# A change to a kernel

A Trainium2 kernel in Tile. Each change is traced through the code before it is run; then its result is given, and at the end why.

## The inputs

The reference program's inputs, by name, type and shape:

~~~text
x: float32 [8, 512, 256]
cond_256: float32 [8, 64]
L0_cond_attn_gamma_w: float32 [256, 64]
L0_cond_attn_beta_w: float32 [256, 64]
L0_cond_W_q: float32 [256, 256]
L0_cond_W_k: float32 [256, 256]
L0_cond_W_v: float32 [256, 256]
L0_cond_W_o: float32 [256, 256]
L0_cond_attn_alpha_w: float32 [256, 64]
L0_cond_ffn_gamma_w: float32 [256, 64]
L0_cond_ffn_beta_w: float32 [256, 64]
L0_cond_gate_w: float32 [1024, 256]
L0_cond_hidden_w: float32 [1024, 256]
L0_cond_out_w: float32 [256, 1024]
L0_cond_out_b: float32 [256]
L0_cond_ffn_alpha_w: float32 [256, 64]
L1_cond_weight: float32 [256]
L1_cond_bias: float32 [256]
L1_cond_lin_w: float32 [256, 64]
L1_cond_lin_b: float32 [256]
~~~

## The kernel

This version passes the check below. Lines that stand in the diff are not repeated here, as marked.

~~~python
from contextlib import ExitStack
import numpy as np
import concourse.bacc as bacc
import concourse.bass as bass
import concourse.tile as tile
from concourse import mybir
from concourse._compat import with_exitstack
from concourse.bass_utils import run_bass_kernel_spmd
from concourse.masks import make_identity
F32 = mybir.dt.float32
F32R = mybir.dt.float32r
I32 = mybir.dt.int32
AF = mybir.ActivationFunctionType
ALU = mybir.AluOpType
AX = mybir.AxisListType
PSUM = bass.MemoryType.PSUM
P = 128
B, L, D = 8, 512, 256
H, DH = 16, 16
DP = 32
VB = 2 * DH + 2
DT = 64
DHID = 4 * D
NC = L // P
NCC = D // P
NF = DHID // P
NCH = 2 * B
L2 = L // 2
HS, KQ = 64, 59
EPS_RMS = 1e-6
EPS_LN = 1e-5
SCALE = 0.25
LEAD = 13
RAMP = 9
T_H = (0, 3, 0, 0, 3)
# ... lines 36 to 47 stand in the diff
    nc = tc.nc
    const = ctx.enter_context(tc.tile_pool(name="const", bufs=1))
    work = ctx.enter_context(tc.tile_pool(name="work", bufs=1))
    small = ctx.enter_context(tc.tile_pool(name="small", bufs=3))
    psum = ctx.enter_context(tc.tile_pool(name="psum", bufs=7, space=PSUM))
    avp = ctx.enter_context(tc.tile_pool(name="avp", bufs=1, space=PSUM))
    dram = ctx.enter_context(tc.tile_pool(name="dram", bufs=1, space=bass.MemoryType.DRAM))
    def bank(name):
        return psum.tile([P, L], F32, tag="bank", name=name)
    def raw_tile(shape, name):
        return work.tile(shape, F32, tag="hT", name=name, bufs=HTB)
    xn_of, x1_of, ob_of = {}, {}, []
    rows_dma, rows_done, pool_mark = [], [], []
    def load(dst, src):
        if pool_mark and not rows_done:
            with tc.issue_after(pool_mark[-1]):
                nc.gpsimd.dma_start(out=dst, in_=src)
        elif rows_dma:
            with tc.issue_after(rows_dma[-1]):
                nc.sync.dma_start(out=dst, in_=src)
        else:
            nc.sync.dma_start(out=dst, in_=src)
    def load_xn(b, half):
        src = a["x"][b].rearrange("(p c) d -> p c d", c=NC)[:, 2 * half : 2 * half + 2]
        if b < 2:
            if half == 0:
                tag, bufs = (("e", EB), ("x1", 2))[b]
                xn_of[b] = work.tile([P, NC, D], F32, tag=tag, name=f"xn{b}", bufs=bufs)
            dst = xn_of[b][:, 2 * half : 2 * half + 2]
        else:
            dst = xn_of[b] = work.tile([P, 2, D], F32, tag="xn", name=f"xn{b}_{half}")
        load(dst, src)
    def load_x1(b):
        x1_of[b] = work.tile([P, NC, D], F32, tag="x1", name=f"x1_{b}", bufs=2)
        load(x1_of[b], a["x"][b].rearrange("(p c) d -> p c d", c=NC))
    for half in range(2):
        load_xn(0, half)
    tT = const.tile([DT + 1, B], F32, name="tT")
    load(tT, a["tT"])
    conda = work.tile([DT + 1, 4 * D], F32, tag="e", name="conda", bufs=EB)
    load(conda, a["condw"][:, : 4 * D])
    wraw = {}
    def load_weight(n):
        wraw[n] = raw_tile([P, NCC, D], f"raw_{n}")
        load(wraw[n], a[n].rearrange("(c p) e -> p c e", p=P))
    for n in ("wq", "wk", "wv"):
        load_weight(n)
    gbT = const.tile([P, 4 * NCC, B], F32, name="gbT")
    NB = 4
    qk2 = [const.tile([P, 2, 2, L], F32R, name=f"qk2_{i}") for i in range(NB)]
    mhalf = const.tile([P, NC], F32, name="mhalf")
    nc.gpsimd.memset(mhalf, -0.5)
    ident = const.tile([P, P], F32, name="ident")
    make_identity(nc, ident)
    def clear_rows(i, engine):
        engine.memset(qk2[i][:, 0].bitcast(F32), 0.0)
        engine.memset(qk2[i][:, 1].bitcast(F32), 1.0)
    clear_rows(0, nc.vector)
    clear_rows(1, nc.gpsimd)
    identr = const.tile([P, P], F32R, name="identr")
    nc.vector.tensor_copy(identr, ident)
    vaug = [const.tile([P, NC * H // 2 * VB + 1], F32, name=f"vaug{i}") for i in range(2)]
    def split(hi, lo, src, hi_engine, lo_engine):
        if hi_engine is nc.scalar:
            nc.scalar.copy(hi, src)
        else:
            hi_engine.tensor_copy(hi, src)
        return lo_engine.tensor_tensor(lo, src, hi.bitcast(F32), ALU.subtract)
    def products(out, pairs):
        n = len(pairs)
        for i, (lh, ll, rh, rl) in enumerate(pairs):
# ... lines 119 to 124 stand in the diff
        if rows_dma:
            pool_mark.append(mark.ins)
        return y
    def squares(ss, src, n, split_squares=False):
        for c in range(n):
            sq = work.tile([P, D], F32, tag="sq", name="sq", bufs=1)
            x, s = src[:, c, :], ss[:, c : c + 1]
            if split_squares and c >= n // 2:
                sq = work.tile([P, D], F32, tag="xs", name="sq")
                nc.vector.scalar_tensor_tensor(sq, x, 1.0, x, ALU.mult, ALU.mult, accum_out=s)
            else:
                nc.scalar.activation(sq, x, AF.Square, accum_out=s)
    def rms_scale(ss, n, tag):
        v = small.tile([P, n], F32, tag=f"ms{tag}", name="ms")
        nc.vector.tensor_scalar(v, ss, 1.0 / D, EPS_RMS, ALU.mult, ALU.add)
        return rsqrt(v, n, tag)
    def normed(dst, src, n, tag, split_squares=False):
        ss = small.tile([P, n], F32, tag=f"ss{tag}", name="ss")
        squares(ss, src, n, split_squares)
        r = rms_scale(ss, n, tag)
        for c in range(n):
            nc.vector.tensor_scalar(dst[:, c, :], src[:, c, :], r[:, c : c + 1], None, ALU.mult)
    def transposed(xs, hi, lo, b, gb0, name, lo_engine):
        ps = bank(f"ps_t{name}").rearrange("p (k l) -> p k l", k=NCC)
        for cc in range(NCC):
            for c in range(2):
                nc.tensor.transpose(
                    ps[:, cc, c * P : (c + 1) * P], xs[:, c, cc * P : (cc + 1) * P], ident
                )
        for cc in range(NCC):
            gamma = gbT[:, gb0 + cc, b : b + 1]
            beta = gbT[:, gb0 + NCC + cc, b : b + 1]
            xf = work.tile([P, L2], F32, tag="xf", name="xf", bufs=3)
            nc.scalar.activation(xf, ps[:, cc], AF.Identity, bias=beta, scale=gamma)
            split(hi[:, cc], lo[:, cc], xf, nc.vector, lo_engine)
    w2p = {}
    def weight_parts(n, hi_engine, lo_engine):
        w2p[n] = tuple(const.tile([P, NCC, D], F32R, name=f"{n}_{i}") for i in "hl")
        return split(*w2p[n], wraw.pop(n), hi_engine, lo_engine)
    def conditions(k):
        ps = bank("ps_gb")
        n = 2 * NCC
        for i in range(k * n, (k + 1) * n):
            nc.tensor.matmul(
                ps[:, (i - k * n) * B : (i - k * n + 1) * B],
                lhsT=conda[:, i * P : (i + 1) * P],
                rhs=tT,
                start=True,
                stop=True,
            )
        nc.scalar.copy(
            gbT[:, k * n : (k + 1) * n].rearrange("p i b -> p (i b)"), ps[:, : n * B]
        )
    xT_of, stage, al_of = {}, {}, {}
    def parts_tile(name):
        return work.tile([P, 2, NCC, L], F32R, tag="T", name=name)
    r_rows = dram.tile([B, L], F32, name="r_rows")
    r_of = {}
    def prep_norm(b):
        if b < 2:
            normed(xn_of[b], xn_of[b], NC, "a", b == 0)
            return
        ss = small.tile([P, NC], F32, tag="ssa", name="ss")
        squares(ss[:, :2], xn_of[b], 2)
        load_xn(b, 1)
        squares(ss[:, 2:], xn_of[b], 2)
        r = rms_scale(ss, NC, "a")
        load(r_rows[b].rearrange("(p c) -> p c", c=NC), r)
        r_of[b] = work.tile([P, L], F32, tag="rb", name=f"rb{b}")
        load(r_of[b], r_rows[b].partition_broadcast(P))
    def prep_transpose(b, half):
        if half == 0:
            xT_of[b] = parts_tile(f"xT{b}")
        t = xT_of[b][:, :, :, half * L2 : (half + 1) * L2]
        if b < 2:
            xs = xn_of[b][:, 2 * half : 2 * half + 2]
            engine = nc.gpsimd if b else nc.vector
            transposed(xs, t[:, 0], t[:, 1], b, 0, f"a{b}_{half}", engine)
            return
        r = r_of[b].rearrange("p (l c) -> p c l", c=NC)[:, 2 * half : 2 * half + 2]
        for cc in range(NCC):
            gamma, beta = gbT[:, cc, b : b + 1], gbT[:, NCC + cc, b : b + 1]
            xf = work.tile([P, L2], F32, tag="xf", name="xf", bufs=3)
            nc.scalar.dma_start(out=xf, in_=a["xT"][b, half, cc])
            x2 = xf.rearrange("p (c l) -> p c l", c=2)
# ... lines 210 to 240 stand in the diff
        dst = qk2[g % NB].rearrange("(r f) i u l -> r f i u l", f=4)
        for u in us:
            rows = slice((2 * gp + u) * 2 * DH, (2 * gp + u + 1) * 2 * DH)
            for f, parts in enumerate((t[:, 1:3], t[:, 1::2], t[:, 0::2])):
                d = nc.sync.dma_start(
# ... lines 246 to 270 stand in the diff
    def unit(i):
        g, r = divmod(i, 8)
        return (g, r // 2, r % 2) if g else (g, r % 4, r // 4)
    nmax, nparts = {}, {}
    def max_unit(i):
        g, qc, u = unit(i)
        if i % 8 == 0:
            nmax[g] = small.tile([P, 2, 2, NC], F32, tag="nm", name=f"nm{i}", bufs=2)
        t = qk2[g % NB]
        for j in range(2):
            ps = bank(f"ps_m{i}_{j}")
            rows = slice(j * HS, j * HS + KQ)
            nc.tensor.matmul(
                ps,
                lhsT=t[rows, 0, u, qc * P : (qc + 1) * P],
                rhs=t[rows, 1, u, :],
                start=True,
                stop=True,
            )
            nc.vector.tensor_reduce(
                nmax[g][:, u, j, qc : qc + 1], ps, AX.X, ALU.max, negate=True
            )
        if i % 8 == 7 and g > 0:
            max_split(g)
    def max_split(g, us=slice(2)):
        if g not in nparts:
            nparts[g] = small.tile([P, 2, 2, 2, NC], F32R, tag="nhl", name=f"nhl{g}", bufs=2)
        t = nparts[g][:, us]
        return split(t[:, :, :, 0], t[:, :, :, 1], nmax[g][:, us], nc.vector, nc.vector)
    def max_rows(g, us=(0, 1)):
        if g >= GD:
            m = small.tile([P, 32], F32, tag="mt", name=f"mt{g}", bufs=2)
            nc.vector.transpose(m, nparts[g].rearrange("p u j t c -> p (u j t c)").bitcast(F32))
            src = dram.tile([8, NC, NC, 32], F32, tag="max", name=f"max{g}", bufs=4)
            nc.sync.dma_start(out=src.rearrange("r c q x -> q (r c) x"), in_=m)
            src = src.rearrange("(u j t) c q x -> j t u (c q x)", u=2, j=2)
            for j in range(2):
                r = j * HS + KQ
                d = nc.sync.dma_start(
                    out=qk2[g % NB][r : r + 5 : 4, 0].bitcast(F32), in_=src[j]
                )
            rows_dma.append(d.ins)
            return
        t = nparts[g][:, us[0] : us[-1] + 1].rearrange("p u j t c -> p (u j t) c")
        n = 4 * len(us)
        ps = bank(f"ps_mt{g}_{us[0]}").bitcast(F32R)[:n]
        for qc in range(NC):
            nc.tensor.transpose(
                ps[:, qc * P : (qc + 1) * P], t[:, :, qc], identr
            )
        m = work.tile([n, L], F32R, tag="mrow", name=f"mrow{g}_{us[0]}")
        nc.scalar.copy(m, ps.bitcast(F32))
        for i in range(2 * len(us)):
            u, j = us[i // 2], i % 2
            r = j * HS + KQ
            d = nc.sync.dma_start(
                out=qk2[g % NB][r : r + 5 : 4, 0, u, :].bitcast(F32),
                in_=m[2 * i : 2 * i + 2].bitcast(F32),
            )
        rows_dma.append(d.ins)
    es = {}
    def score_unit(i):
        g, kc, u = unit(i)
        t = qk2[g % NB]
        e = work.tile([P, 2, L], F32, tag="e", name=f"e{i}", bufs=EB)
        for j in range(2):
            ps = bank(f"ps_s{i}_{j}")
            rows = slice(j * HS, (j + 1) * HS)
            nc.tensor.matmul(
                ps,
                lhsT=t[rows, 1, u, kc * P : (kc + 1) * P],
                rhs=t[rows, 0, u, :],
                start=True,
                stop=True,
            )
            nc.scalar.activation(e[:, j, :], ps, AF.Exp, scale=SCALE)
        es[g, kc, u] = e
    avs, ovs, ods = {}, {}, {}
    def values(g, kc, us=(1, 0)):
        b, i = divmod(g, 4)
        if g not in avs:
            avs[g] = avp.tile([P, L], F32, tag="av", name=f"av{g}")
        for u in us:
            e = es.pop((g, kc, u))
            for j in (1, 0):
                h = 2 * u + j
                v = (kc * H // 2 + 2 * i + u) * VB + 3 * j
                nc.tensor.matmul(
                    avs[g][h * DP : (h + 1) * DP, :],
                    lhsT=vaug[b % 2][:, v : v + DP],
                    rhs=e[:, j, :],
                    start=(kc == 0),
                    stop=(kc == NC - 1),
                )
        if kc < NC - 1 or 1 not in us:
            return
        sb = work.tile([P, L], F32, tag="avsb", name=f"avsb{g}")
        nc.scalar.copy(sb, avs.pop(g))
        c, gp = divmod(i, 2)
# ... lines 370 to 433 stand in the diff
        nc.gpsimd.tensor_tensor(w2, rows[:, 0, :], rows[:, 0, :], ALU.mult)
# ... lines 435 to 443 stand in the diff
    def load_wgh(f):
        raw = raw_tile([P, 2, NCC, P], f"rawg{f}")
        load(raw, a["wgh"][f])
        split(wgh[0][:, f], wgh[1][:, f], raw, nc.scalar, nc.gpsimd)
    def load_wout(f):
        raw = raw_tile([P, 2, D], f"rawo{f}")
        load(raw, a["wout"][f : f + 2].rearrange("f p d -> p f d"))
        split(wout[0][:, f : f + 2], wout[1][:, f : f + 2], raw, nc.scalar, nc.gpsimd)
    alf, shf, abf, xs_of, fT, hTs, accs = {}, {}, {}, {}, {}, {}, {}
    cond_rows = dram.tile([B, 4 * D], F32, name="cond_rows")
    def load_condw():
        w = work.tile([DT + 1, 3 * D], F32, tag="x1", name="condw", bufs=2)
        load(w, a["condw"][:, 4 * D :])
        return w
    def condition_rows():
        al = work.tile([B, D], F32, tag="ala", name="rows_a")
        fr = work.tile([B, 3, D], F32, tag="fr", name="rows_f", bufs=2)
        for i, (dst, f) in enumerate(
            ((al, AF.Copy), (fr[:, 0, :], AF.Copy), (fr[:, 1, :], AF.Tanh))
        ):
            ps = bank(f"ps_c{i}")[:B, :D]
            nc.tensor.matmul(
                ps, lhsT=tT, rhs=w[:, i * D : (i + 1) * D], start=True, stop=True
            )
            nc.scalar.activation(dst, ps, f)
        sh = fr[:, 1, :]
        nc.gpsimd.tensor_tensor(sh, sh, rows[:B, 1, :], ALU.add)
        nc.gpsimd.tensor_tensor(sh, sh, rows[:B, 0, :], ALU.mult)
        nc.gpsimd.tensor_tensor(sh, sh, rows[:B, 1, :], ALU.add)
        nc.gpsimd.tensor_tensor(fr[:, 2, :], fr[:, 0, :], ob_of.pop(), ALU.mult)
        load(cond_rows[:, :D], al)
        load(cond_rows[:, D:], fr.rearrange("p i d -> p (i d)"))
    def ffn_rows(b):
        t = work.tile([P, 3, D], F32, tag="fr", name=f"fr{b}", bufs=2)
# ... lines 478 to 545 stand in the diff
            nc.vector.bn_stats(st[:, i, :], x2[:, i, :])
            nc.vector.bn_aggr(mv[:, i, :], st[:, i, :])
# ... lines 548 to 600 stand in the diff
        at(T_W + 2 * f, load_wgh, f)
# ... lines 602 to 608 stand in the diff
        nc.gpsimd.memset(t, 1.0)
    conditions(0)
    weight_parts("wk", nc.scalar, nc.gpsimd)
    last = weight_parts("wv", nc.scalar, nc.gpsimd)
    with tc.issue_after(last.ins):
        for i in (2, 3):
            clear_rows(i, nc.gpsimd)
# ... lines 616 to 633 stand in the diff
                    max_unit(i)
            else:
                max_unit(i)
            if i % 4 == 3:
                split0 = max_split(0, slice(i // 4, i // 4 + 1))
        for half in range(2):
# ... lines 640 to 658 stand in the diff
            if i % 2 == 1 and 11 <= i <= nu + 1:
# ... lines 660 to 665 stand in the diff
    l1 = {k[len("L1_cond_") :]: v for k, v in g.items() if k.startswith("L1_cond_")}
    tT = np.ones((DT + 1, B), np.float32)
    tT[:DT] = g["cond_256"].T
    condw = np.zeros((DT + 1, 7 * D), np.float32)
    names = ("attn_gamma_w", "attn_beta_w", "ffn_gamma_w", "ffn_beta_w", "attn_alpha_w", "ffn_alpha_w")
    for i, w in enumerate([l0[n] for n in names] + [l1["lin_w"]]):
        condw[:DT, i * D : (i + 1) * D] = w.T
# ... lines 673 to 682 stand in the diff
        "xT": xT,
        "tT": tT,
        "condw": condw,
        "wq": l0["W_q"].T,
# ... lines 687 to 693 stand in the diff
        "weight": l1["weight"],
# ... lines 695 to 701 stand in the diff
    }
    out = nc.dram_tensor("out", (B, L, D), F32, kind="ExternalOutput").ap()
    with tile.TileContext(nc, schedule_with_timeline_sim=True) as tc:
        block_kernel(tc, aps, out)
    r = run_bass_kernel_spmd(nc, [arrays], core_ids=[0])
    return r.results[0]["out"]
~~~

## The check

Each version is built for the chip and then run in the instruction-level simulator with its race detector on. The run must end, and the outputs must be finite and agree with the reference within bounds. A version can fail by a data race, a semaphore race, a deadlock, NaN or inf, wrong values, a read of memory that it has not written, or a refusal by the build. The simulator fills memory that was never written with NaN and refuses most reads of bytes that still belong to an earlier tile. Tile gives a tile its slot at its first write; tiles of one tag take their slots in the order in which the code first writes them, while other ready work may be reordered; a deadlock over slots is found when the kernel is built. The race detector takes semaphore waits and drains, with what follows from them, as order. Queue order serves between TensorE's matmuls and transposes, except in the row-tile case below; on another engine it does not order a compute instruction's write after an earlier compute instruction's read, whatever the distance. It also counts as data races, when nothing orders them, two engines on one PSUM bank and 32-partition quadrant, reads included; two matmuls from different row tiles of one tiling mode into one bank and quadrant; and two Pool instructions in which different Q7 cores both read or both write the same 16 partitions, the cores being counted from each operand's start partition. A wait on an engine's compute instruction covers its earlier compute instructions. Most reads of SBUF or PSUM bytes last written under another tensor's name are refused, padding included.

## Change 1, to the kernel above

~~~diff
--- before.py
+++ after.py
@@ -36,12 +36,15 @@
 HTB = 4
 EB = 5
 T_W = 7
-PREP = {1: (4, (8, 9), (14, 14, 23, 24), (10, 15), (14, 19, 28, 34)), 2: (-1, (12, 12), (15, 15, 22, 22), (14, 18), (16, 18, 30, 33)), 3: (-5, (11, 11), (14, 14, 24, 26), (19, 16), (15, 20, 31, 36))}
-OUT = {0: (4, 6, (7, 7), (10, 10)), 1: (3, 5, (6, 6), (9, 10))}
-FFN = {0: (22, (10, 10), (6, 8), (5, 4)), 1: (19, (10, 13), (5, 10), (7, 5)), 2: (23, (7, 8), (4, 5), (8, 5)), 3: (21, (5, 9), (4, 5), (7, 7))}
+PREP = {1: (4, (8, 9), (14, 24), 10, (14, 19, 28, 34)), 2: (-5, (11, 11), (14, 23), 18, (16, 20, 31, 36))}
+T_DEN = 3
+T_AO = 8
+T_FFN = 12
+FILL = 1450.0
 T_MR = 4
 T_MR0 = 5
 GD = 8
+AFTER = mybir.DependencyInfo(mybir.DependencyClass.Sync, mybir.DependencyReason.DATA)
 ORDERED = {mybir.EngineType.PE}
 @with_exitstack
 def block_kernel(ctx: ExitStack, tc: tile.TileContext, a: dict, out: bass.AP):
@@ -119,6 +122,43 @@
             nc.tensor.matmul(out, lhsT=lh, rhs=rh, start=(i == 0), stop=False)
             nc.tensor.matmul(out, lhsT=lh, rhs=rl, start=False, stop=False)
             nc.tensor.matmul(out, lhsT=ll, rhs=rh, start=False, stop=(i == n - 1))
+    def dual(banks, items):
+        n = len(items[0])
+        ends = []
+        def half(k, i, phase, r):
+            out, lhsT, rhs = items[k][i]
+            rows = slice(r * HS, (r + 1) * HS)
+            return nc.tensor.matmul(
+                out,
+                lhsT=lhsT[rows],
+                rhs=rhs[rows],
+                start=(phase == i == 0),
+                stop=(phase == 1 and i == n - 1),
+            )
+        for phase in range(2):
+            if phase:
+                yield None
+            for i in range(n):
+                def step(i=i, phase=phase):
+                    if i < n - 1:
+                        first = half(phase, i, phase, 0)
+                        half(1 - phase, i, phase, 1)
+                    else:
+                        half(1 - phase, i, phase, 1)
+                        ends.append(half(phase, i, phase, 0))
+                    if phase and i == 0:
+                        tc.add_manual_dep(
+                            first.ins, ends[0].ins.name, AFTER, reason="halves of the rows share a bank"
+                        )
+                yield step, items[0][i][2]
+    def full(banks, items):
+        for its in items:
+            for i, (out, lhsT, rhs) in enumerate(its):
+                def step(i=i, out=out, lhsT=lhsT, rhs=rhs, n=len(its)):
+                    nc.tensor.matmul(out, lhsT=lhsT, rhs=rhs, start=(i == 0), stop=(i == n - 1))
+                yield step, rhs
+    def three(out, lh, ll, rh, rl):
+        return [(out, lh, rh), (out, lh, rl), (out, ll, rh)]
     def rsqrt(v, n, tag):
         y = small.tile([P, n], F32, tag=f"y{tag}", name=f"y{tag}")
         mark = nc.gpsimd.tensor_tensor(y, v, mhalf[:, :n], ALU.pow)
@@ -210,31 +250,22 @@
             nc.vector.scalar_tensor_tensor(x2, x2, gamma, r, ALU.mult, ALU.mult)
             hi, lo = t[:, 0, cc], t[:, 1, cc]
             nc.scalar.activation(xf, xf, AF.Identity, bias=beta)
-            split(hi, lo, xf, nc.vector, nc.gpsimd)
-    qk_ps = {}
-    def prep_qk(n, i, l0=0, l1=L):
+            split(hi, lo, xf, nc.scalar, nc.gpsimd)
+    def prep_qk(n, mode):
         b, c = divmod(n, 2)
         x = xT_of[b]
-        wh, wl = w2p[("wq", "wk")[i]]
-        if l0 == 0:
-            qk_ps[n, i] = bank(f"ps_qk{n}_{i}")
-        ps = qk_ps[n, i][:, l0:l1]
-        products(
-            ps,
-            [
-                (
-                    wh[:, cc, c * P : (c + 1) * P],
-                    wl[:, cc, c * P : (c + 1) * P],
-                    x[:, 0, cc, l0:l1],
-                    x[:, 1, cc, l0:l1],
-                )
-                for cc in range(NCC)
-            ],
-        )
-        if i == 0 and l0 == 0:
-            stage[n] = work.tile([P, 4, L], F32R, tag="qks", name=f"qks{n}")
-        t = stage[n][:, :, l0:l1]
-        split(t[:, 1 + i], t[:, 3 * i], ps, nc.scalar, nc.vector)
+        ps = [bank(f"ps_qk{n}_{i}") for i in range(2)]
+        col = slice(c * P, (c + 1) * P)
+        items = []
+        for i in range(2):
+            wh, wl = w2p[("wq", "wk")[i]]
+            items.append([])
+            for cc in range(NCC):
+                items[i] += three(ps[i], wh[:, cc, col], wl[:, cc, col], x[:, 0, cc], x[:, 1, cc])
+        yield from mode(ps, items)
+        t = stage[n] = work.tile([P, 4, L], F32R, tag="qks", name=f"qks{n}")
+        for i in range(2):
+            split(t[:, 1 + i], t[:, 3 * i], ps[i], nc.scalar, nc.vector)
     def qk_rows(g, us=(0, 1)):
         n, gp = divmod(g, 2)
         t = stage[n]
@@ -246,25 +277,30 @@
                     out=dst[:, f, :, u, :].bitcast(F32), in_=parts[rows].bitcast(F32)
                 )
         rows_dma.append(d.ins)
-    def prep_v(b, half):
-        x = xT_of[b]
-        wh, wl = w2p["wv"]
-        ps = bank(f"ps_v{b}_{half}").rearrange("p (c d) -> p c d", d=D)
-        for i in range(2):
-            c = slice((2 * half + i) * P, (2 * half + i + 1) * P)
-            products(
-                ps[:, i, :],
-                [
-                    (x[:, 0, cc, c], x[:, 1, cc, c], wh[:, cc, :], wl[:, cc, :])
-                    for cc in range(NCC)
-                ],
-            )
+    def token_products(ps, x, w):
+        return [
+            [
+                item
+                for i in range(2)
+                for cc in range(NCC)
+                for c in (slice((2 * k + i) * P, (2 * k + i + 1) * P),)
+                for item in three(
+                    ps[k].rearrange("p (c d) -> p c d", d=D)[:, i],
+                    x[:, 0, cc, c], x[:, 1, cc, c], w[0][:, cc], w[1][:, cc],
+                )
+            ]
+            for k in range(2)
+        ]
+    def prep_v(b, mode):
+        ps = [bank(f"ps_v{b}_{k}") for k in range(2)]
+        yield from mode(ps, token_products(ps, xT_of[b], w2p["wv"]))
         n = NC * H // 2
         dst = vaug[b % 2][:, : n * VB].rearrange("p (g e) -> p g e", e=VB)
-        dst = dst[:, half * n // 2 : (half + 1) * n // 2]
-        src = ps.rearrange("p c (h j d) -> p (c h) j d", j=2, d=DH)
-        for j in range(2):
-            nc.scalar.copy(dst[:, :, 3 * j : 3 * j + 2 * DH - 1 : 2], src[:, :, j])
+        for k in range(2):
+            half = dst[:, k * n // 2 : (k + 1) * n // 2]
+            src = ps[k].rearrange("p (g j d) -> p g j d", j=2, d=DH)
+            for j in range(2):
+                nc.scalar.copy(half[:, :, 3 * j : 3 * j + 2 * DH - 1 : 2], src[:, :, j])
     def load_alpha(b):
         al_of[b] = work.tile([P, D], F32, tag="ala", name=f"ala{b}")
         load(al_of[b], cond_rows[b, :D].partition_broadcast(P))
@@ -370,64 +406,52 @@
         if gp == 0:
             ovs[b, c] = work.tile([P, L], F32, tag="ov", name=f"ov{b}_{c}", bufs=2)
         if i == 0:
-            ods[b] = work.tile([H, L], F32, tag="od", name=f"od{b}")
+            ods[b] = small.tile([P, 64], F32, tag="od", name=f"od{b}", bufs=2)
         nc.sync.dma_start(out=ovs[b, c][gp * HS : (gp + 1) * HS, :], in_=sb[0::2, :])
         for j in range(2):
-            r = 4 * i + j
             first = (1, DP + 29)[j]
-            nc.sync.dma_start(out=ods[b][r : r + 3 : 2, :], in_=sb[first :: 2 * DP, :])
-    rhl, rrow, o_of = {}, {}, {}
+            for u in range(2):
+                r = (4 * i + 2 * u + j) * 8
+                nc.sync.dma_start(
+                    out=ods[b][r : r + 8, :],
+                    in_=sb[first + 2 * DP * u : first + 2 * DP * u + 1, :].rearrange("a (k l) -> a k l", k=8),
+                )
+    o_of, den_of = {}, {}
+    den_rows = dram.tile([B, H, L], F32, name="den_rows")
     def denominators(b):
-        od = ods.pop(b)
-        ps = bank(f"ps_d{b}")[:, : NC * H]
-        for c in range(NC):
-            nc.tensor.transpose(
-                ps[:, c * H : (c + 1) * H], od[:, c * P : (c + 1) * P], ident[:H, :H]
-            )
-        r = small.tile([P, NC, H], F32, tag="rec", name="rec", bufs=1)
-        nc.vector.reciprocal(r, ps.rearrange("p (c h) -> p c h", h=H))
-        t = small.tile([P, NC, 2, H], F32R, tag="rhl", name="rhl", bufs=1)
-        split(t[:, :, 0], t[:, :, 1], r, nc.vector, nc.vector)
-        rhl[b] = t
-    def denominator_rows(b):
-        t = rhl.pop(b)
-        ps = bank(f"ps_dr{b}").bitcast(F32R)[: 2 * H]
-        for c in range(NC):
-            nc.tensor.transpose(
-                ps[:, c * P : (c + 1) * P], t[:, c].rearrange("p t h -> p (t h)"), identr
-            )
-        rrow[b] = work.tile([2 * H, L], F32R, tag="rrow", name=f"rrow{b}")
-        nc.scalar.copy(rrow[b], ps.bitcast(F32))
+        r = small.tile([P, 64], F32, tag="rec", name="rec", bufs=2)
+        nc.vector.reciprocal(r, ods.pop(b))
+        nc.sync.dma_start(out=den_rows[b].rearrange("h (k l) -> (h k) l", l=64), in_=r)
+        for c in range(2):
+            t = den_of[b, c] = work.tile([P, L], F32, tag="den", name=f"den{b}_{c}", bufs=2)
+            src = den_rows[b, c * 8 : (c + 1) * 8].unsqueeze(1).broadcast_to([8, DH, L])
+            nc.sync.dma_start(out=t, in_=src)
     def normalized(b, c):
         if c == 0:
             o_of[b] = parts_tile(f"o{b}")
         ov = ovs.pop((b, c))
-        ps = bank(f"ps_n{b}_{c}")
-        nc.tensor.matmul(ps, lhsT=selr[:, c, :], rhs=rrow[b], start=True, stop=True)
-        nc.vector.tensor_tensor(ov, ov, ps, ALU.mult)
+        nc.vector.tensor_tensor(ov, ov, den_of.pop((b, c)), ALU.mult)
         split(o_of[b][:, 0, c], o_of[b][:, 1, c], ov, nc.scalar, nc.gpsimd)
-    def attention_out(b, half):
-        o = o_of[b]
-        wh, wl = w2p["wo"]
-        ps = bank(f"ps_ao{b}_{half}").rearrange("p (c d) -> p c d", d=D)
-        for i in range(2):
-            c = slice((2 * half + i) * P, (2 * half + i + 1) * P)
-            products(
-                ps[:, i, :],
-                [(o[:, 0, k, c], o[:, 1, k, c], wh[:, k, :], wl[:, k, :]) for k in range(NCC)],
-            )
-        t = work.tile([P, 2, D], F32, tag="t", name=f"ao{b}_{half}", bufs=2)
-        nc.vector.tensor_tensor(
-            t, ps, al_of[b].unsqueeze(1).broadcast_to([P, 2, D]), ALU.mult
-        )
-        two = x1_of[b][:, 2 * half : 2 * half + 2, :]
-        engine = nc.vector if b == B - 1 else nc.gpsimd
-        engine.tensor_tensor(two, t, two, ALU.add)
-    rows = const.tile([P, 2, D], F32, name="rows")
+    def attention_out(b, mode):
+        ps = [bank(f"ps_ao{b}_{k}") for k in range(2)]
+        yield from mode(ps, token_products(ps, o_of[b], w2p["wo"]))
+        for k in range(2):
+            t = work.tile([P, 2, D], F32, tag="t", name=f"ao{b}_{k}", bufs=2)
+            nc.vector.tensor_tensor(
+                t,
+                ps[k].rearrange("p (c d) -> p c d", d=D),
+                al_of[b].unsqueeze(1).broadcast_to([P, 2, D]),
+                ALU.mult,
+            )
+            two = x1_of[b][:, 2 * k : 2 * k + 2, :]
+            engine = nc.vector if b == B - 1 else nc.gpsimd
+            engine.tensor_tensor(two, t, two, ALU.add)
+        for k in range(2):
+            ffn_norm(b, k)
+    rows = work.tile([P, 2, D], F32, tag="xs", name="rows")
     w2 = const.tile([P, D], F32, name="w2")
     wgh = [const.tile([P, NF, 2, NCC, P], F32R, name=f"wgh_{i}") for i in "hl"]
     wout = [const.tile([P, NF, D], F32R, name=f"wout_{i}") for i in "hl"]
-    selr = const.tile([2 * H, 2, P], F32R, name="selr")
     def load_rows():
         for i, n in enumerate(("weight", "bias")):
             load(rows[:, i, :], a[n].partition_broadcast(P))
@@ -435,9 +459,6 @@
         ob = work.tile([B, D], F32, tag="t", name="ob", bufs=2)
         load(ob, a["out_b"].partition_broadcast(B))
         ob_of.append(ob)
-        sel = raw_tile([2 * H, 2, P], "sel")
-        load(sel, a["sel"])
-        nc.gpsimd.tensor_copy(selr, sel)
     def load_wo():
         load_weight("wo")
         weight_parts("wo", nc.scalar, nc.gpsimd)
@@ -478,68 +499,94 @@
         load(t.rearrange("p i d -> p (i d)"), cond_rows[b, D:].partition_broadcast(P))
         alf[b], shf[b], abf[b] = t[:, 0], t[:, 1], t[:, 2]
     def ffn_norm(b, half):
-        xs = work.tile([P, 2, D], F32, tag="xs", name=f"xs{b}_{half}")
-        normed(xs, x1_of[b][:, 2 * half : 2 * half + 2], 2, "f")
-        xs_of[b, half] = xs
+        if half == 0:
+            xs_of[b] = work.tile([P, NC, D], F32, tag="xs", name=f"xs{b}")
         two = x1_of[b][:, 2 * half : 2 * half + 2, :]
+        ss = small.tile([P, 2], F32, tag="ssf", name="ss")
+        squares(ss, two, 2)
+        r = rms_scale(ss, 2, "f")
+        for c in range(2):
+            nc.scalar.activation(
+                xs_of[b][:, 2 * half + c], two[:, c], AF.Copy, scale=r[:, c : c + 1]
+            )
         nc.gpsimd.tensor_tensor(
             two, two, abf[b].unsqueeze(1).broadcast_to([P, 2, D]), ALU.add
         )
-    def ffn_transpose(b, half):
-        t = work.tile([P, 2, NCC, L2], F32R, tag="fT", name=f"fT{b}_{half}", bufs=2)
-        transposed(xs_of.pop((b, half)), t[:, 0], t[:, 1], b, 2 * NCC, f"f{b}_{half}", nc.gpsimd)
-        fT[b, half] = t
-    def hidden(b, half, f):
-        x = fT[b, half]
-        ps = bank(f"ps_h{b}_{half}_{f}").rearrange("p (i l) -> p i l", i=2)
-        for i in range(2):
-            products(
-                ps[:, i],
-                [
-                    (wgh[0][:, f, i, cc], wgh[1][:, f, i, cc], x[:, 0, cc], x[:, 1, cc])
-                    for cc in range(NCC)
-                ],
-            )
-        h = work.tile([P, L2], F32, tag="h", name=f"h{b}_{half}_{f}", bufs=2)
-        nc.scalar.activation(h, ps[:, 0], AF.Tanh, scale=0.5)
-        nc.vector.scalar_tensor_tensor(h, h, 1.0, ps[:, 0], ALU.add, ALU.mult)
-        nc.vector.scalar_tensor_tensor(h, h, 0.5, ps[:, 1], ALU.mult, ALU.mult)
-        t = work.tile([P, 2, L2], F32R, tag="hT", name=f"hT{b}_{half}_{f}", bufs=HTB)
-        split(t[:, 0], t[:, 1], h, nc.scalar, nc.gpsimd)
-        hTs[b, half, f] = t
-    def ffn_out(b, half, f):
-        last = (b, half) == (B - 1, 1)
-        if f == 0:
-            if last:
-                accs[b, half] = [bank(f"ps_y{b}_{half}_{c}")[:, :D].unsqueeze(1) for c in range(2)]
-            else:
-                t = bank(f"ps_y{b}_{half}").rearrange("p (c d) -> p c d", d=D)
-                accs[b, half] = [t[:, c : c + 1] for c in range(2)] + [t]
-        ps, t = accs[b, half], hTs.pop((b, half, f))
-        for c in range(2):
-            for i, j in ((0, 0), (0, 1), (1, 0)):
-                nc.tensor.matmul(
-                    ps[c][:, 0],
-                    lhsT=t[:, i, c * P : (c + 1) * P],
-                    rhs=wout[j][:, f, :],
-                    start=(f == 0 and (c == 0 or last) and i == j == 0),
-                    stop=(f == NF - 1 and (c == 1 or last) and i == 1),
+    def ffn_transpose(b, mode):
+        xs = xs_of.pop(b)
+        ps = [bank(f"ps_t{b}_{k}").rearrange("p (i c l) -> p i c l", i=NCC, l=HS) for k in range(2)]
+        for cc in range(NCC):
+            for c in range(NC):
+                def step(cc=cc, c=c):
+                    for k in range(2):
+                        rows = slice(k * HS, (k + 1) * HS)
+                        nc.tensor.transpose(
+                            ps[k][:, cc, c],
+                            xs[rows, c, cc * P : (cc + 1) * P],
+                            ident[rows, rows],
+                        )
+                yield step, ident
+        t = fT[b] = work.tile([P, 2, NCC, L], F32R, tag="fT", name=f"fT{b}")
+        for cc in range(NCC):
+            gamma = gbT[:, 2 * NCC + cc, b : b + 1]
+            beta = gbT[:, 3 * NCC + cc, b : b + 1]
+            xf = work.tile([P, L], F32, tag="xf", name="xf", bufs=3)
+            xf4 = xf.rearrange("p (c k l) -> p k c l", c=NC, k=2)
+            for k in range(2):
+                nc.scalar.activation(xf4[:, k], ps[k][:, cc], AF.Identity, bias=beta, scale=gamma)
+            split(t[:, 0, cc], t[:, 1, cc], xf, nc.vector, nc.gpsimd)
+    def hidden(b, half, fp, mode):
+        x = fT[b]
+        cols = slice(half * L2, (half + 1) * L2)
+        ps = [bank(f"ps_h{b}_{half}_{fp}_{i}") for i in range(2)]
+        items = [
+            [
+                item
+                for k in range(2)
+                for cc in range(NCC)
+                for item in three(
+                    ps[i][:, k * L2 : (k + 1) * L2],
+                    wgh[0][:, 2 * fp + k, i, cc], wgh[1][:, 2 * fp + k, i, cc],
+                    x[:, 0, cc, cols], x[:, 1, cc, cols],
                 )
-        if f < NF - 1:
-            return
-        if last:
+            ]
+            for i in range(2)
+        ]
+        yield from mode(ps, items)
+        h = work.tile([P, L], F32, tag="h", name=f"h{b}_{half}_{fp}", bufs=2)
+        nc.scalar.activation(h, ps[0], AF.Tanh, scale=0.5)
+        nc.vector.scalar_tensor_tensor(h, h, 1.0, ps[0], ALU.add, ALU.mult)
+        nc.vector.scalar_tensor_tensor(h, h, 0.5, ps[1], ALU.mult, ALU.mult)
+        t = work.tile([P, 2, 2, L2], F32R, tag="hT", name=f"hT{b}_{half}_{fp}", bufs=HTB)
+        flat = t.rearrange("p i k l -> p i (k l)")
+        split(flat[:, 0], flat[:, 1], h, nc.scalar, nc.gpsimd)
+        hTs[b, half, fp] = t
+    def ffn_out(b, half, mode):
+        ps = [bank(f"ps_y{b}_{half}_{c}")[:, :D] for c in range(2)]
+        ts = [hTs.pop((b, half, fp)) for fp in range(NF // 2)]
+        items = [
+            [
+                (ps[c], ts[f // 2][:, i, f % 2, c * P : (c + 1) * P], wout[j][:, f])
+                for f in range(NF)
+                for i, j in ((0, 0), (0, 1), (1, 0))
+            ]
+            for c in range(2)
+        ]
+        if mode is full:
             for c in range(2):
-                finish(b, 2 * half + c, ps[c])
+                yield from mode(ps[c : c + 1], items[c : c + 1])
+                finish(b, 2 * half + c, ps[c : c + 1])
         else:
-            finish(b, 2 * half, ps[2])
+            yield from mode(ps, items)
+            finish(b, 2 * half, ps)
     def finish(b, c0, ps):
-        n = ps.shape[1]
+        n = len(ps)
         x2 = x1_of[b][:, c0 : c0 + n, :]
         t = work.tile([P, 2, D], F32, tag="t", name=f"t{b}_{c0}", bufs=2)[:, :n]
-        nc.vector.tensor_tensor(
-            t, ps, alf[b].unsqueeze(1).broadcast_to([P, n, D]), ALU.mult
-        )
-        nc.vector.tensor_tensor(x2, t, x2, ALU.add)
+        for i in range(n):
+            nc.vector.tensor_tensor(t[:, i], ps[i], alf[b], ALU.mult)
+        engine = nc.vector if n == 1 else nc.gpsimd
+        engine.tensor_tensor(x2, t, x2, ALU.add)
         st = small.tile([P, n, 6], F32, tag="st", name="st")
         mv = small.tile([P, n, 2], F32, tag="mv", name="mv")
         for i in range(n):
@@ -548,53 +595,57 @@
         v = small.tile([P, n], F32, tag="v", name="v")
         nc.vector.tensor_scalar(v, mv[:, :, 1], EPS_LN, None, ALU.add)
         r = rsqrt(v, n, "l")
-        for i in range(n):
-            xi = x2[:, i, :]
-            nc.vector.scalar_tensor_tensor(xi, xi, mv[:, i, 0:1], w2, ALU.subtract, ALU.mult)
-        for i in range(n):
-            xi = x2[:, i, :]
-            nc.vector.scalar_tensor_tensor(xi, xi, r[:, i : i + 1], shf[b], ALU.mult, ALU.add)
+        if n == 1:
+            nc.vector.scalar_tensor_tensor(x2[:, 0], x2[:, 0], mv[:, 0, 0:1], w2, ALU.subtract, ALU.mult)
+            nc.vector.scalar_tensor_tensor(x2[:, 0], x2[:, 0], r, shf[b], ALU.mult, ALU.add)
+        else:
+            m = small.tile([P, n], F32, tag="m", name="m")
+            nc.vector.scalar_tensor_tensor(m, mv[:, :, 0], -1.0, r, ALU.mult, ALU.mult)
+            for i in range(n):
+                nc.scalar.activation(
+                    x2[:, i], x2[:, i], AF.Identity, bias=m[:, i : i + 1], scale=r[:, i : i + 1]
+                )
+            for op, row in ((ALU.mult, w2), (ALU.add, shf[b])):
+                engine.tensor_tensor(x2, x2, row.unsqueeze(1).broadcast_to([P, n, D]), op)
         nc.sync.dma_start(
             out=out[b].rearrange("(p c) d -> p c d", c=NC)[:, c0 : c0 + n, :], in_=x2
         )
-    plan = {}
+    plan, jobs, due, rowed = {}, [], [], {0, 1}
     def at(t, f, *args):
         plan.setdefault(t, []).append((f, args))
+    def job(t, f, *args):
+        jobs.append((t, len(jobs), f, args))
     UB = 32
+    nu = UB * B
     for b in range(B):
         t = UB * (b - 1)
         if b > 0:
             if b > 1:
-                at(t - 12, load_xn, b, 0)
-            norm, tr, qk, v, r = PREP[min(b, 3)]
+                at(t + PREP[2][0] - 7, load_xn, b, 0)
+            norm, tr, qk, v, r = PREP[min(b, 2)]
             at(t + norm, prep_norm, b)
             for half in range(2):
                 at(t + tr[half], prep_transpose, b, half)
-                at(t + qk[half], prep_qk, 2 * b, half)
-                at(t + v[half], prep_v, b, half)
-                at(t + qk[2 + half], prep_qk, 2 * b + 1, half)
+                job(t + qk[half], prep_qk, 2 * b + half)
+            job(t + v, prep_v, b)
             for i in range(4):
-                at(t + r[i], qk_rows, 4 * b + i)
+                at(t + r[i], due.append, 4 * b + i)
         if b == 1:
             at(t + UB + 18, rows_done.append, True)
         at(t + UB + 18, load_x1, b)
         at(t + UB + 30, load_alpha, b)
+        at(t + UB + 26, ffn_rows, b)
         t = UB * (b + 1)
-        d, dr, n, o = OUT[min(b, 1)]
-        at(t + d, denominators, b)
-        at(t + dr, denominator_rows, b)
+        at(t + T_DEN, denominators, b)
         for half in range(2):
-            at(t + n[half], normalized, b, half)
-            at(t + o[half], attention_out, b, half)
-        t_f, fn, ft, y = FFN[min(b, 1) if b < B - 2 else b - B + 4]
-        at(t + t_f - fn[0] - 4, ffn_rows, b)
+            at(t + T_DEN + 3, normalized, b, half)
+        job(t + T_AO, attention_out, b)
+        job(t + T_FFN, ffn_transpose, b)
         for half in range(2):
-            t0 = t + t_f + 16 * half
-            at(t0 - fn[half], ffn_norm, b, half)
-            at(t0 - ft[half], ffn_transpose, b, half)
-            for f in range(NF):
-                at(t0 + 2 * f, hidden, b, half, f)
-                at(t0 + 2 * f + y[half], ffn_out, b, half, f)
+            for fp in range(NF // 2):
+                job(t + T_FFN + 2 + 12 * half + 2 * fp, hidden, b, half, fp)
+            job(t + T_FFN + 10 + 12 * half, ffn_out, b, half)
+    jobs.sort(key=lambda j: j[:2])
     at(T_W - 4, load_rows)
     at(T_W - 2, load_wo)
     for f in range(NF):
@@ -602,7 +653,6 @@
         if f % 2 == 0:
             at(T_W + 1 + 2 * f, load_wout, f)
     at(24, condition_rows)
-    nu = UB * B
     prep_norm(0)
     weight_parts("wq", nc.vector, nc.gpsimd)
     for t in vaug:
@@ -616,18 +666,19 @@
     with tc.manual_schedule(engines=ORDERED):
         for half in range(2):
             prep_transpose(0, half)
-        for half in range(2):
-            for i in range(2):
-                prep_qk(0, i, half * L2, (half + 1) * L2)
+        def run(gen):
+            for step in gen:
+                if step is not None:
+                    step[0]()
+        run(prep_qk(0, full))
         conditions(1)
         qk_rows(0, (0,))
         qk_rows(0, (1,))
         qk_rows(1)
-        prep_v(0, 0)
-        prep_v(0, 1)
+        run(prep_v(0, full))
         for i in range(8):
             if i == 6:
-                prep_qk(1, 0)
+                run(prep_qk(1, full))
                 max_rows(0, (0,))
             if i >= 4:
                 with tc.issue_after(split0.ins):
@@ -640,19 +691,43 @@
             load_xn(1, half)
         w = load_condw()
         m = 8
-        at(T_H[0], max_rows, 0, (1,))
-        at(T_H[2], prep_qk, 1, 1)
-        at(T_H[3], qk_rows, 2)
-        at(T_H[4], qk_rows, 3)
-        for i in range(max(plan) + 1):
+        at(0, max_rows, 0, (1,))
+        at(0, due.append, 2)
+        at(3, due.append, 3)
+        fill = {"gen": None, "credit": 0.0, "others": 0, "free": 0}
+        def filler(i, credit):
+            fill["credit"] = min(fill["credit"] + credit, 2 * FILL)
+            while fill["credit"] > 0:
+                if fill["others"] < fill["free"]:
+                    assert i < nu + 2, i
+                    return
+                if fill["gen"] is None:
+                    if not jobs or jobs[0][0] > i:
+                        return
+                    _, _, f, args = jobs.pop(0)
+                    fill["gen"] = f(*args, dual if i < nu - 6 else full)
+                step = next(fill["gen"], False)
+                if step is False:
+                    fill["gen"] = None
+                elif step is None:
+                    fill["free"] = fill["others"] + 2
+                else:
+                    step[0]()
+                    fill["credit"] -= step[1].free_size() / 2.4 * 1.1
+        for i in range(max(max(plan), nu + 8) + 1):
             if i < nu:
                 score_unit(i)
+                fill["others"] += 1
+            filler(i, FILL / 2)
+            if i < nu:
                 for _ in range(2):
-                    if m < min(nu, i + min(LEAD, RAMP + i // 2) + 1):
+                    if m < min(nu, i + min(LEAD, RAMP + i // 2) + 1) and m // 8 in rowed:
                         max_unit(m)
                         m += 1
+                        fill["others"] += 1
                 if i % 8 == (T_MR if i > 8 else T_MR0) and i < nu - 8:
                     max_rows(i // 8 + 1)
+            filler(i, FILL / 2)
             if 1 <= i <= 8:
                 g, kc, u = unit(i - 1)
                 values(g, kc, (u,))
@@ -660,6 +735,12 @@
                 values(*unit(i - 3)[:2])
             for f, args in plan.get(i, ()):
                 f(*args)
+            while due and due[0] // 2 in stage:
+                rowed.add(due[0])
+                qk_rows(due.pop(0))
+        for i in range(nu + 9, nu + 3 * UB):
+            filler(i, 1e9)
+        assert not jobs and fill["gen"] is None
 def kernel(**inputs):
     g = {k: np.asarray(v) for k, v in inputs.items()}
     l0 = {k[len("L0_cond_") :]: v for k, v in g.items() if k.startswith("L0_cond_")}
@@ -673,10 +754,6 @@
     condw[DT, 6 * D :] = l1["lin_b"]
     def hidden_blocks(w):
         return w.reshape(NF, P, NCC, P).transpose(0, 3, 2, 1)
-    sel = np.zeros((2, H, 2, 8, DH), np.float32)
-    for h in range(H):
-        sel[:, h, h // 8, h % 8] = 1.0
-    sel = sel.reshape(2 * H, 2, P)
     xT = g["x"].reshape(B, P, 2, 2, NCC, P).transpose(0, 2, 4, 5, 3, 1).reshape(B, 2, NCC, P, L2)
     arrays = {
         "x": g["x"],
@@ -687,7 +764,6 @@
         "wk": l0["W_k"].T,
         "wv": l0["W_v"].T,
         "wo": l0["W_o"].T,
-        "sel": sel,
         "wgh": np.stack([hidden_blocks(l0["gate_w"]), hidden_blocks(l0["hidden_w"])], axis=2),
         "wout": l0["out_w"].T.reshape(NF, P, D),
         "out_b": l0["out_b"],
@@ -695,7 +771,7 @@
         "bias": l1["bias"],
     }
     arrays = {k: np.ascontiguousarray(v) for k, v in arrays.items()}
-    nc = bacc.Bacc("TRN2", target_bir_lowering=False, num_devices=1)
+    nc = bacc.Bacc("TRN2", target_bir_lowering=False, num_devices=1, dynamic_dma_scratch_size=4096)
     aps = {
         k: nc.dram_tensor(k, v.shape, mybir.dt.from_np(v.dtype), kind="ExternalInput").ap()
         for k, v in arrays.items()
~~~

### Trace

1. The hunks, in order.
- Constants: `PREP` reshaped; `T_DEN`, `T_AO`, `T_FFN`, `FILL`, `AFTER` (a Sync dependency) added.
- `dual`, `full`: matmul generators, with `three` listing their operands; `dual` cuts K into rows 0:64 and 64:128 over two banks.
- `split` in `prep_transpose`: `hi` moves to ScalarE. `prep_qk` takes two banks, tag `qks`.
- `token_products`, `prep_v`: two banks of two column halves each; writes `vaug`.
- `od` becomes [128, 64]; `den_rows` in DRAM, tags `rec`, `den` (bufs 2); `attention_out` calls `ffn_norm`; `rows` moves to tag `xs`; `selr` goes.
- `load_rows` loses `sel`.
- `xs` becomes [128, 4, 256], `fT` [128, 2, 2, 512], `h` [128, 512], `hT` [128, 2, 2, 256]; `ffn_transpose` uses 64-row transposes; `ffn_out` pops four `hT` tiles.
- `finish` gains `m` and a ScalarE/GpSimd path; `plan`, `jobs`, `due`, `rowed`; `ffn_rows` moves.
- `nu` moves up; the prologue runs `full`; `filler` joins the main loop.
- Host: `sel` dropped; DMA scratch set to 4096 bytes.

2. Do the `start` flags survive two column halves in one bank? In `prep_v`, `items[k]` holds 12 matmuls: six into columns 0:256, six into 256:512. `full` sets `start=(i == 0)`. The Trainium skill, "PSUM — Partial Sum Buffer", states that such a matmul clears the written bits over the whole bank on its quadrants. Item 0 writes 128 partitions, so item 6 finds clear bits and overwrites, and 7 to 11 add. In `dual`, phase 0 gives bank 0 rows 0:64 and bank 1 rows 64:128, each started at i = 0; phase 1 gives each bank the other rows without `start`. Both banks receive the whole contraction once.

3. Are the two row tiles of `dual` ordered on each bank? Two row tiles meet on every bank, and queue order does not cover that. Name the matmuls for n = 12.
- Phase 0, i = 0..10: A_i (bank 0, rows 0:64), then B_i (bank 1, rows 64:128). At i = 11 the order flips: B_11, then A_11, which is `ends[0]`.
- Phase 1, i = 0: C_0 (bank 1, rows 0:64) is `first`, then D_0 (bank 0, rows 64:128).
- The conflicts are C against B and D against A. `tc.add_manual_dep(first.ins, ends[0].ins.name, AFTER, ...)` is meant to make C_0 wait for A_11. A wait on A_11 covers B_11 and everything earlier, and D_0 follows C_0 in the queue.
- The direction of the two arguments is not fixed by the printed code. With A_11 issued first under `manual_schedule`, only the reading "C_0 waits on A_11" is satisfiable. Under that reading both conflicts are closed.

4. Do `score_unit` and `max_unit` now conflict with a job's bank? They also issue 64-row matmuls, j = 0 on rows 0:64 and j = 1 on rows 64:128, each into a fresh `bank` tile. A slot passes from a job to a score tile only after release, which follows the job's ScalarE or VectorE reader, itself waiting on the last matmul. `ffn_transpose` keeps rows 0:64 on `ps[0]` and rows 64:128 on `ps[1]` throughout; its shape is 2 × 4 × 64 = 512 columns. `xf4[:, k]` puts token (c, k, l) at column c·128 + k·64 + l, matching the earlier layout.

5. Bank slots. A job holds two of the seven across several trips; jobs run one at a time through `fill["gen"]`. Score and max banks are released by readers that need only earlier matmuls, so five rotating slots do not block.

6. Tag `hT`, `HTB = 4`. `ffn_out` needs `hT` for fp = 0..3 live together: exactly four slots. For b = 0, t = 32: hidden at 46, 48, 50, 52; `ffn_out` half 0 at 54; hidden half 1 at 58 onward. Jobs are sorted by time, so the first half-1 tile is written after `ffn_out` half 0 has issued all its reads. The raw weight tiles share the tag but are loaded at steps 5 to 21, each released by its `split`. No cycle forms.

7. Tag `xs`, one slot. Writers in code order: the prologue's `sq` tiles (`split_squares`), `rows` (first written by `load_rows` at step 3), then `xs0` in `ffn_norm` from step 40 onward. `rows` is read for `w2` and by `condition_rows` at step 24. All printed readers come before `xs0`. `finish` uses `w2` and `shf`, not `rows`. `xs_of[b]` is read by `ffn_transpose` at t + 12, before `xs_of[b + 1]`.

8. Denominators. For g = 4b + i, r = (4i + 2u + j)·8 runs 0, 16, 8, 24 for i = 0 and up to 120 for i = 3: all 128 partitions are written, head 4i + 2u + j on 8 partitions of 64. The source partition is `first + 64u`, as in the removed strided form. The last `values` call for b = 0 comes at i = 33 or 35 (the line under the printed `if` decides with `unit(i - 3)`): units 24..31 need i − 3 = 30, so i = 33. `denominators` runs at 35, after it. `den_rows[b]` viewed `(h k) l` matches; `den` row h·16 + d receives head c·8 + h, the mapping `sel` gave. The rearranged SBUF source keeps dim 0 as one partition and steps 64 elements inside it, which the DMA rule permits.

9. Can lagging jobs break a Python lookup or a tag order? Credit is 1450 per trip, 46400 per batch. Cost per batch in `dual`, at free size / 2.4 × 1.1: `prep_qk` 2 × 12 × 235 = 5640; `prep_v` 24 × 117 = 2816; `attention_out` 2816; eight `hidden` 8 × 2816 = 22528; `ffn_out` 2 × 48 × 117 = 11264; transposes about 500. The sum is 45500, just under the credit, and pauses at `yield None` lose some.
- `prep_qk` lag delays `rowed`. `score_unit(i)` is not gated, and `max_rows(i // 8 + 1)` needs `nparts[g]`, made only once `max_unit` reaches 8g + 7. For b = 1: `prep_qk(2)` is due at 14 and costs two trips; `due` takes g = 4 at 14; `max_rows(4)` is at i = 28, while m may reach i + 13. No job competes yet.
- For b = 2, `prep_qk(4)` is due at 46 behind `attention_out` (40), `ffn_transpose` (44) and the first `hidden` (46); `max_rows(8)` is at 60. `prep_qk(5)` at 55 queues behind four `hidden`, `prep_v` and `ffn_out`: about 25000 from step 46, ending near 66 to 68; `max_rows(10)` is at 76 and eight max units need four trips. The margin is a few trips, and the backlog can grow by batch.
- `load_x1(b + 2)` at t + 50 needs the slot of `x1_b`, whose last `finish` is due at t + 34 plus lag. If the lag passes 16, the load is traced ahead of the `out` DMA on the sync queue; that queue is outside `ORDERED`, so the scheduler may hold it. `ffn_rows` and `alf`, `shf` are keyed by b, with two `fr` slots: `fr{b+2}` at t + 58.

10. The assertion `i < nu + 2`. `dual` is chosen only for i < nu − 6, but a `dual` job started late needs two more units after its pause; units continue to nu − 1, so a job begun at nu − 7 reaches its pause within about four trips and is freed. Later jobs run `full`, which never pauses.

11. SBUF, per partition. Growth: `xs` +2 KiB, `h` +2, `hT` +8 (2 → 4 KiB × 4), `den` +4, `xf` +3, `od`/`rec` about +0.75; `fT` stays 8. Shrinkage: `rows` −2, `selr` −1, `od` −2, `rrow` −2, `rhl` −0.5. Net about +12 KiB, against 12 KiB freed by the scratch going from 16 KiB to 4096 bytes. The total is not formed here. The Trainium skill, "Debugging Trainium Hangs", names an overfull Pool descriptor carveout as a hang cause; `load` issues GpSimd DMAs early, and its capacity at 4096 bytes is not stated.

12. Engine legality. GpSimd's new operands in `finish` (`t`, `x2`, `w2`, `shf`) are all SBUF on 128 partitions; each VectorE op has at most one PSUM input. The normalisation x·r − mean·r equals the old form.

13. Weighing. No fault is certain on the printed lines. Possible ones, by order met: a space or lookup refusal at build (steps 9, 11), then a row-tile race if the manual edge yields no semaphore wait. The riskiest new access is D_0 into bank 0 after A_11; the `add_manual_dep` line with Sync-class `AFTER` closes it. The forecast is a pass, with modest confidence.

Verdict before the run: it passes the check (chance of passing: 52 in 100).

### Result

The version failed with a data race.

~~~text
PsumBankConflict: PSUM bank conflict (core 0): PE WRITE(ps_v1_1_638) and the earlier PE WRITE(ps_v1_1_638) both use PSUM bank 6, partitions 0-31, and nothing orders them: the earlier instruction is PE instruction #191 and engine PE is only synchronized with PE instructions through #167. PSUM collision: two Tensor Engine matmuls from different row tiles (stationary operands at SBUF partitions 64 and 0, tiling mode 64x128) write the same PSUM bank quadrant (partitions 0-127 and 0-127) without ordering. The PE array runs different row tiles of one tiling mode concurrently; on trn2 this is NRT error 1004 (PSUM_COLLISION) at 4 or more fp32 columns per matmul and silently wrong sums at 1-2 columns.
Prior Instruction I-661 :  PE Matmult out=[dt.float32@ps_v1_1_638_set+256:[[512, 128], [1, 256]]] in=[dt.float32r@wv_h_149_set+33024:[[512, 64], [1, 256]], dt.float32r@xT1_582_set+132992:[[2048, 64], [1, 128]]] start_tensor_calc=False stop_tensor_calc=False tile_size=(64, 128) tile_position=(64, 0) 
Current Instruction I-679 :  PE Matmult out=[dt.float32@ps_v1_1_638_set:[[512, 128], [1, 256]]] in=[dt.float32r@wv_h_149_set:[[512, 64], [1, 256]], dt.float32r@xT1_582_set+256:[[2048, 64], [1, 128]]] start_tensor_calc=False stop_tensor_calc=False tile_size=(64, 128) tile_position=(0, 0) 
~~~

## Trying a fix

Step 3 took the manual edge as closing B against C; the run meets the condition that step 13 left open. Current I-679 writes `ps_v1_1` from rows 0, `wv_h` and `xT1` at +256: that is C_0, phase 1, i = 0. Prior I-661, PE #191, lies in columns 256:512, rows 64, with `xT1` offset 132992 = 64·2048 + 1024 + 512 + 384: low part, cc = 1, last token block, so B_11. A_11 follows it. C_0 knows PE only through #167, so the `AFTER` edge from one PE instruction to another gave no semaphore wait; queue order does not serve across row tiles. Every `dual` job shares this. A repair has to pass order through another engine: a VectorE instruction waits on A_11, and C_0 waits on that instruction. Placed in `dual`, it mends all of its callers.

~~~diff
--- before.py
+++ after.py
@@ -138,4 +138,9 @@
         for phase in range(2):
             if phase:
+                t = small.tile([P, 1], F32, tag="turn", name="turn", bufs=1)
+                turn = nc.vector.tensor_tensor(t, mhalf[:, :1], mhalf[:, :1], ALU.mult)
+                tc.add_manual_dep(
+                    turn.ins, ends[0].ins.name, AFTER, reason="rows of the first phase are done"
+                )
                 yield None
             for i in range(n):
@@ -149,5 +154,5 @@
                     if phase and i == 0:
                         tc.add_manual_dep(
-                            first.ins, ends[0].ins.name, AFTER, reason="halves of the rows share a bank"
+                            first.ins, turn.ins.name, AFTER, reason="halves of the rows share a bank"
                         )
                 yield step, items[0][i][2]
~~~

`turn` waits on A_11, hence on B_11, and C_0 waits on `turn`; D_0 follows C_0, so both banks change row tiles after a real wait. No partial sum is read. The new tile holds one column in one slot, a small addition to a total that the build accepted. The main risk is that a Sync edge between two engines also yields no wait; a second is a fault in later jobs that this early stop hid. Chance of passing: 66 in 100.

The patched version passed the check.

The patch cures the fault: the run confirms that waits through VectorE order the row tiles, though the patched version was not run on a chip. It gives up some freedom, since phase 1 now also waits for VectorE work queued before `turn`. "A repair has to pass order through another engine" is too strong: the check also takes "drains" as order, so the VectorE instruction is one way.

## Why change 1 failed

The deciding rule comes from the message and from the Trainium skill, "PSUM — Partial Sum Buffer", which agree: different row tiles of one tiling mode writing one bank and quadrant need software synchronisation. Before the change `prep_v` ran on all 128 rows, so no second row tile met its bank. Within one tile, Tile orders two TensorE accesses to one bank by the queue alone, and the manual edge added no wait to that.

The collision is a hardware error, but A_11 and at least two units lie between the pair, so overlap on a chip is unsettled (not run).

The trace in hindsight. Step 3 listed the right conflicts, "C against B and D against A", then closed them with "Under that reading both conflicts are closed." It tested only the direction of the edge and assumed that a Sync-class edge between two matmuls becomes a semaphore wait. The printed code gave grounds for doubt: `first = half(phase, i, phase, 0)` and `ends.append(half(phase, i, phase, 0))` are both TensorE matmuls, a pair for which queue order is accepted.

Step 13 named "a row-tile race if the manual edge yields no semaphore wait", but then held that the `add_manual_dep` line "closes it", which is the same false step. It also chose "D_0 into bank 0 after A_11" as riskiest, although C_0 is issued before D_0 and is met first.

Two details are inexact, without bearing on the failure. Step 4 gives `max_unit` 64-row matmuls, but `KQ` makes them 59 rows, from partitions 0 and 64. Step 6 puts the raw weight tiles at steps 5 to 21, but those of `wq`, `wk` and `wv` are loaded before the loop.

The sums of steps 9 and 11 recount correctly (about 45500; about +12 KiB). The patched version differs only in `dual`, its one-column tile included, so it carries those space and lookup risks and passes.

To carry over. When matmuls from different row tiles of one tiling mode write one PSUM bank and quadrant, check that a wait or a drain that covers the earlier row tile's matmuls stands before the first write of the other one. A manual edge between two matmuls is not by itself evidence of such a wait.
